# A change to a kernel

A Trainium2 kernel in raw Bass. Each change is traced through the code before it is run; then its result is given, and at the end why.

## The inputs

From the reference program:

~~~python
kernel_name = 'mk_lm_tower_d1_tok_ids768_r4_78b94b'
~~~

The reference program's inputs, by name, type and shape:

~~~text
x: int32 [16, 128]
mask_BS_i1_0: int32 [16, 128]
L0_tok_word_emb: float32 [50257, 192]
L0_tok_pos_emb: float32 [512, 192]
L0_tok_type_emb: float32 [2, 192]
L0_tok_ln_gamma: float32 [192]
L0_tok_ln_beta: float32 [192]
L0_attn_w_qkv: float32 [576, 192]
L0_attn_w_proj: float32 [192, 192]
L0_attn_b_proj: float32 [192]
L0_ffn_Wsc: float32 [192, 4]
L0_ffn_bsc: float32 [4]
L0_ffn_W1c: float32 [4, 192, 768]
L0_ffn_b1c: float32 [4, 768]
L0_ffn_W2c: float32 [4, 768, 192]
L0_ffn_b2c: float32 [4, 192]
L0_ffn_Wsu: float32 [192, 4]
L0_ffn_bsu: float32 [4]
L0_ffn_W1u: float32 [4, 192, 768]
L0_ffn_b1u: float32 [4, 768]
L0_ffn_W2u: float32 [4, 768, 192]
L0_ffn_b2u: float32 [4, 192]
~~~

## The kernel

This version passes the check below. Parts that the changes do not touch are left out, as marked.

~~~python
from contextlib import ExitStack
import concourse.bass as bass
from concourse import mybir
F32 = mybir.dt.float32
F16 = mybir.dt.float16
BF16 = mybir.dt.bfloat16
I32 = mybir.dt.int32
ALU = mybir.AluOpType
ACT = mybir.ActivationFunctionType
AX = mybir.AxisListType.X
ds = bass.ds
P = 128
SEQS = 16
NT = SEQS
N = NT * P
D = 192
D2 = D - P
DX = 2 * P
HEADS = 12
HD = D // HEADS
RG = 4
CH = HEADS // RG
QC = CH * P
F = 768
FC = F // P
E = 4
# ... lines 27 to 29 left out
TT = TC + TU
EPS = 1e-5
XS = 2.0 ** 11
QS = 2.0 ** 4
VS = 2.0 ** -3
GS = 2.0 ** 6
UN = 1.0 / (XS * XS)
SCORE = HD ** -0.5 / (QS * QS)
TIE = 2.0 ** -28
WE = 2 * F + FC * D
def upto(engine, semaphore, count):
    if not isinstance(count, int) or count > 0:
        engine.wait_ge(semaphore, count)
def alone(engine, passed):
    engine.sem_inc(passed, 1)
def within(i, n):
    return not isinstance(i, int) or 0 <= i < n
def build(nc, ids, types, word, pos, type_emb, gamma, beta, wqkvp, b_proj,
          wr, br, wexp, b1, b2, xrows, prow_dram, out):
    with ExitStack() as ctx:
        def sb(name, shape, dt):
            return ctx.enter_context(nc.sbuf_tensor(name, shape, dt))
        def sem(name):
            return ctx.enter_context(nc.semaphore(name))
        ident = sb("ident", [P, P], F32)
        before = sb("before", [P, P], F16)
        ones = sb("ones", [P, P], F16)
        low_rows = sb("low_rows", [P, 1], F32)
        low_heads_i = sb("low_heads_i", [P, 1], I32)
        low_heads = sb("low_heads", [P, 1], F32)
        minus_half = sb("minus_half", [P, 1], F32)
        iota_s = sb("iota_s", [P, P], F32)
# ... lines 62 to 68 stand in the diff
        ty = sb("ty", [P, 2, D], F32)
# ... lines 70 to 72 left out
        wr_sb = sb("wr_sb", [P, 2, 2 * E], F32)
# ... lines 74 to 76 left out
        AC = 2 * QC + D + D
        w_hi = sb("w_hi", [P, AC], F16)
        w_lo = sb("w_lo", [P, AC], F16)
        w_mix = sb("w_mix", [P, AC], F16)
        w_tmp = sb("w_tmp", [P, AC], F16)
# ... lines 82 to 87 stand in the diff
        h = sb("h", [P, 2, D], F32)
        hb = sb("hb", [P, 4, D], F32)
        stats = sb("stats", [P, 3, 6], F32)
        mv = sb("mv", [P, 3, 2], F32)
        vare = sb("vare", [P, 3, 1], F32)
        rstd = sb("rstd", [P, 3, 1], F32)
        xn = sb("xn", [P, 2, DX], F32)
        att = sb("att", [P, DX], F32)
        t_hi = sb("t_hi", [P, 2 * DX], F16)
        t_lo = sb("t_lo", [P, 2 * DX], F16)
# ... lines 98 to 101 left out
        v_sb = sb("v_sb", [P, 2, HEADS, HD + 1], F32)
        rawmax = sb("rawmax", [P, RG, CH], F32)
        negmax = sb("negmax", [P, RG, CH], F32)
        probs = sb("probs", [P, RG, CH, P], F32)
        probs_t = sb("probs_t", [P, RG, CH, P], F32)
# ... lines 107 to 113 stand in the diff
        lg = sb("lg", [P, R2, E], F32)
# ... lines 115 to 123 left out
        scale = sb("scale", [P, R2], F32)
# ... lines 125 to 150 left out
        st = stage[:, :, :].rearrange("p a n -> p (a n)")
# ... lines 152 to 158 left out
        experts = sb("experts", [1, TT], I32)
        idx_in = sb("idx_in", [P, TT], I32)
        idx_out = sb("idx_out", [P, TT], I32)
        slot_scale = sb("slot_scale", [P, TT], F32)
        now_in = sb("now_in", [P, 2, 1], I32)
        now_out = sb("now_out", [P, 2, 1], I32)
        act = st[:, N // 2:N // 2 + 2 * F].rearrange("p (a f) -> p a f", a=2)
        act_hi = st[:, N // 2 + 2 * F:N // 2 + 3 * F].bitcast(F16).rearrange("p (a f) -> p a f", a=2)
        hs = h2[:, :, :].rearrange("p t d -> p (t d)")
        act_lo = hs[:, 0:F].bitcast(F16).rearrange("p (a f) -> p a f", a=2)
        xg = hs[:, F:F + 2 * DX].rearrange("p (a d) -> p a d", a=2)
        xg_hi = hs[:, F + 2 * DX:F + 3 * DX].bitcast(F16).rearrange("p (a d) -> p a d", a=2)
        xg_lo = hs[:, F + 3 * DX:F + 4 * DX].bitcast(F16).rearrange("p (a d) -> p a d", a=2)
        yb = hs[:, F + 4 * DX:F + 4 * DX + D]
        y = hs[:, F + 4 * DX + D:F + 4 * DX + 3 * D].rearrange("p (a d) -> p a d", a=2)
        bank = ctx.enter_context(nc.psum_tensor("bank", [P, 8, 512], F32))
        T_BANK, Q_BANK = 6, 7
        s_ids, s_small, s_wqkv, s_biases = sem("s_ids"), sem("s_small"), sem("s_wqkv"), sem("s_biases")
        s_exp = [sem("s_exp0"), sem("s_exp1")]
        s_word = sem("s_word")
        s_out0, s_x = sem("s_out0"), sem("s_x")
        s_pm_st, s_pm_ld = sem("s_pm_st"), sem("s_pm_ld")
        s_gather, s_scatter = sem("s_gather"), sem("s_scatter")
        s_const, s_pconst, s_types, s_pt = sem("s_const"), sem("s_pconst"), sem("s_types"), sem("s_pt")
        s_dconst = sem("s_dconst")
        s_whi, s_wsplit, s_ehi, s_esplit = sem("s_whi"), sem("s_wsplit"), sem("s_ehi"), sem("s_esplit")
        s_warm = sem("s_warm")
        s_past_dve, s_past_pool, s_past_sp = sem("s_past_dve"), sem("s_past_pool"), sem("s_past_sp")
        s_tsel, s_e0, s_e = sem("s_tsel"), sem("s_e0"), sem("s_e")
# ... lines 188 to 190 left out
        s_rs = [sem(f"s_rs{n}") for n in range(3)]
        s_h1, s_hg, s_h, s_hb, s_xn = sem("s_h1"), sem("s_hg"), sem("s_h"), sem("s_hb"), sem("s_xn")
        s_T, s_Thi, s_Tlo = sem("s_T"), sem("s_Thi"), sem("s_Tlo")
        s_Q, s_K, s_VY = sem("s_Q"), sem("s_K"), sem("s_VY")
        s_qlow, s_q, s_khi, s_klo = sem("s_qlow"), sem("s_q"), sem("s_khi"), sem("s_klo")
        s_v, s_h2 = sem("s_v"), sem("s_h2")
        s_S = [sem(f"s_S{r}") for r in range(RG)]
        s_max, s_nmax = sem("s_max"), sem("s_nmax")
        s_P = [sem(f"s_P{r}") for r in range(RG)]
        s_PT = [sem(f"s_PT{r}") for r in range(RG)]
        s_PTe = [sem(f"s_PTe{r}") for r in range(RG)]
        s_O, s_rd, s_att = sem("s_O"), sem("s_rd"), sem("s_att")
        s_xn2 = sem("s_xn2")
        s_X2, s_x2t, s_L, s_lg = sem("s_X2"), sem("s_x2t"), sem("s_L"), sem("s_lg")
# ... lines 205 to 207 left out
        s_route = sem("s_route")
        s_pmc, s_pmT, s_pmt = sem("s_pmc"), sem("s_pmT"), sem("s_pmt")
        s_less, s_cnt = sem("s_less"), sem("s_cnt")
        s_now_in, s_now_out = sem("s_now_in"), sem("s_now_out")
# ... lines 212 to 214 left out
        s_ghi, s_glo = sem("s_ghi"), sem("s_glo")
# ... lines 216 to 233 stand in the diff
                    if t in (0, TC):
                        engine.wait_ge(s_route, 1 + (t == TC))
                    first = max(t - 1, 0)
# ... lines 237 to 254 left out
                one(t)
# ... lines 256 to 262 stand in the diff
                sp.dma_start(ty[:, n, :], type_emb[n:n + 1, :].broadcast_to([P, D])).then_inc(s_small, 16)
# ... lines 264 to 291 stand in the diff
            sp.dma_start(prow[:, :], prow_dram.unsqueeze(0).broadcast_to([P, N])).then_inc(s_pm_ld, 16)
            sp.wait_ge(s_pm_ld, 16)
# ... lines 294 to 305 stand in the diff
                               base=0, pattern=[[1, P]], channel_multiplier=-1).then_inc(s_const, 1)
            pool.wait_ge(s_const, 3)
            pool.memset(low_rows[P // 2:P, :], XS).then_inc(s_const, 1)
# ... lines 309 to 311 left out
            pool.tensor_tensor(pos_sb[:, :], pos_sb[:, :], ty[:, 0, :], ALU.add).then_inc(s_pt, 1)
            pool.tensor_tensor(ty[:, 1, :], ty[:, 1, :], ty[:, 0, :], ALU.subtract).then_inc(s_pt, 1)
            pool.tensor_copy(types_f[:, :], types_sb[:, :]).then_inc(s_types, 1)
# ... lines 315 to 366 stand in the diff
            pool.iota(iota_t[:, :], pattern=[[1, TC]], base=0, channel_multiplier=0,
                      allow_small_or_imprecise_dtypes=True).then_inc(s_const, 1)
            pool.iota(token1[:, :], pattern=[[P, NT]], base=1, channel_multiplier=1,
                      allow_small_or_imprecise_dtypes=True).then_inc(s_const, 1)
            pool.affine_select(out=tie[:, :], in_=tie[:, :], compare_op=ALU.is_ge, fill=TIE,
                               base=N - P, pattern=[[-1, 2 * N - P]], channel_multiplier=1).then_inc(s_dconst, 1)
            pool.wait_ge(s_x, 16 * NT)
            pool.wait_ge(s_out0, 16 * NT)
            def tiles(t, par, e, ranks=False):
                g = t + 2
                if within(g, TT):
                    if isinstance(g, int) and g in (0, TC):
# ... lines 379 to 385 stand in the diff
                        out=xg[:, par, :], out_offset=None, in_=xrows,
                        in_offset=bass.IndirectOffsetOnAxis(ap=now_in[:, par, :], axis=0)).then_inc(s_gather, 16)
                o, opar = t - 2, par
                if within(o, TT):
# ... lines 390 to 394 left out
                    pool.indirect_dma_start(
                        out=out, out_offset=bass.IndirectOffsetOnAxis(ap=now_out[:, opar, :], axis=0),
                        in_=y[:, opar, :], in_offset=None, bounds_check=N - 1, oob_is_err=False,
                        compute_op=ALU.add).then_inc(s_scatter, 16)
            slot_steps(pool, tiles, {})
            pool.wait_ge(s_scatter, 16 * TT)
        @block.scalar
# ... lines 402 to 423 stand in the diff
                                                   bias=negmax[:, r, c:c + 1], scale=SCORE)
                        ins.then_inc(s_P[r], 1)
                def evac_pt(r):
                    if within(i, NT):
                        act_e.wait_ge(s_PT[r], i + 1)
# ... lines 429 to 443 stand in the diff
                    act_e.activation(q_low[:, :], bank[:, Q_BANK, 0:QC], ACT.Copy,
                                     scale=low_heads[:, :]).then_inc(s_qlow, 1)
# ... lines 446 to 458 stand in the diff
            act_e.wait_ge(s_pmT, 1)
            act_e.activation(pmt[:, :], bank[0:NT, 2, 0:P], ACT.Copy).then_inc(s_pmt, 1)
            act_e.activation(q_low[0:1, 0:1], ident[0:1, 0:1], ACT.Gelu).then_inc(s_warm, 1)
# ... lines 462 to 480 left out
        def _(dve):
            stt = dve.scalar_tensor_tensor
            dve.wait_ge(s_const, 5)
            dve.tensor_scalar(low_heads_i[:, :], low_heads_i[:, :], HD, None, ALU.bitwise_and).then_inc(s_r, 1)
            dve.wait_ge(s_r, 1)
            dve.memset(v_sb[:, :, :, HD:HD + 1], 1.0).then_inc(s_v, 1)
# ... lines 487 to 505 stand in the diff
            def body(i, par):
                j, k = i + 2, i + 1
                def maxima(r):
                    if within(i, NT):
                        dve.wait_ge(s_S[r], i + 1)
                        dve.tensor_reduce(rawmax[:, r, :],
                                          bank[:, r, 0:QC].rearrange("p (c k) -> p c k", c=CH),
# ... lines 513 to 549 stand in the diff
                    stt(out=q_sb[:, 1 - par, :], in0=bank[:, Q_BANK, 0:QC], scalar=UN * QS, in1=q_low[:, :],
                        op0=ALU.mult, op1=ALU.subtract).then_inc(s_q, 1)
# ... lines 552 to 602 stand in the diff
                count[0] += 1
                ins.then_inc(s_r, 1)
                dve.wait_ge(s_r, count[0])
            dve.wait_ge(s_lg, NT)
# ... lines 607 to 742 left out
        def _(pe):
            pe.wait_ge(s_const, 5)
            pe.wait_ge(s_wsplit, 2)
            def five(out_ap, terms):
                for n, (lhs, rhs) in enumerate(terms):
                    ins = pe.matmul(out_ap, lhs, rhs, start=(n == 0), stop=(n == 4))
                return ins
# ... lines 750 to 756 stand in the diff
                    for r in range(RG):
                        upto(pe, s_P[r], i)
                        rows = slice(32 * r, 32 * r + 32)
                        for c in range(CH):
                            cols = slice(c * P, (c + 1) * P)
                            pe.matmul(bank[:, r, cols], q_sb[rows, par, cols], k_hi[rows, par, cols],
                                      start=True, stop=False)
# ... lines 764 to 785 stand in the diff
                        for c in range(CH):
                            hi, lo, mix = parts(base + c * P, P)
                            ins = five(bank[:, b, c * P:(c + 1) * P],
# ... lines 789 to 851 stand in the diff
            pe.transpose(bank[0:NT, 2, 0:P], pm_c[:, :], ident[:, :]).then_inc(s_pmT, 1)
# ... lines 853 to 857 left out
            def invert(u):
                n_t = TC if u == 0 else TU
                pe.wait_ge(s_perm, u + 1)
                at = bank[:, 7, 256:256 + 2 * n_t].rearrange("p (a t) -> p a t", a=2)
                for n in range(NT):
                    ins = pe.matmul(at, oh_s[:, n, :], oh_m[:, n, :, 0:n_t], start=(n == 0), stop=(n == NT - 1))
# ... lines 864 to 870 stand in the diff
                if within(t + 1, TT):
# ... lines 872 to 922 left out
def kernel(**inputs):
# ... lines 924 to 928 left out
    laid = {}
# ... lines 930 to 942 left out
    laid["wqkvp"] = halves(np.concatenate(twice + [w[:, 2 * D:], a["L0_attn_w_proj"].T], axis=1))
    wr = np.concatenate([a["L0_ffn_Wsc"], a["L0_ffn_Wsu"]], axis=1)
    laid["wr"] = halves(wr).transpose(1, 0, 2)
# ... lines 946 to 954 stand in the diff
    arrays, args = {}, []
    for name in _ORDER:
        arrays[f"in_{name}"] = np.ascontiguousarray(laid[name])
        args.append(nc.dram_tensor(f"in_{name}", laid[name].shape, mb.dt.from_np(laid[name].dtype),
                                   kind="ExternalInput").ap())
    args.append(nc.dram_tensor("xrows", (N, DX), mb.dt.float32).ap())
# ... lines 961 to 965 left out
~~~

## The check

Each version is built for the chip and then run in the instruction-level simulator with its race detector on. The run must end, and the outputs must be finite and agree with the reference within bounds. A version can fail by a data race, a semaphore race, a deadlock, NaN or inf, wrong values, a read of memory that it has not written, or a refusal by the build. The simulator fills memory that was never written with NaN and refuses most reads of bytes that still belong to an earlier tile.

## Change 1, to the kernel above

~~~diff
--- before.py
+++ after.py
@@ -62,7 +62,7 @@
         iota_t = sb("iota_t", [P, TC], F32)
         token1 = sb("token1", [P, NT], F32)
         tie = sb("tie", [P, 2 * N - P], BF16)
-        ids_sb = sb("ids_sb", [P, NT], I32)
+        ids_sb = sb("ids_sb", [P, NT + 1], I32)
         types_sb = sb("types_sb", [P, NT], I32)
         types_f = sb("types_f", [P, NT], F32)
         pos_sb = sb("pos_sb", [P, D], F32)
@@ -82,6 +82,7 @@
         stage = sb("stage", [P, 2, WE], F32)
         e_hi = sb("e_hi", [P, 2 * E, WE], F16)
         e_lo = sb("e_lo", [P, 2 * E, WE], F16)
+        piece_cols = ((0, 2 * F), (2 * F, WE))
         we = sb("we", [P, 2, D], F32)
         tsel = sb("tsel", [P, D], F32)
         h1 = sb("h1", [P, D], F32)
@@ -107,7 +108,7 @@
         rden = sb("rden", [P, HEADS, 1], F32)
         h2 = sb("h2", [P, NT, D], F32)
         xn2 = sb("xn2", [P, 2, DX], F32)
-        x2t = sb("x2t", [P, DX], F32)
+        x2t = sb("x2t", [P, 2, P], F32)
         logits = sb("logits", [P, NT, 2 * E], F32)
         R2 = NT * 2
         top = sb("top", [P, R2], F32)
@@ -216,18 +217,25 @@
         s_Y, s_yb, s_y = sem("s_Y"), sem("s_yb"), sem("s_y")
         N_CONST = 8
         wide = lambda t: t.rearrange("p t d -> p (t d)")
+        all_hi, all_lo = wide(e_hi[:, :, :]), wide(e_lo[:, :, :])
         def steps(engine, body):
-            for i in range(-2, 3):
+            for i in range(-2, 5):
                 body(i, i % 2)
-            with engine.Fori(3, NT - 4, 2) as i:
+            with engine.Fori(5, NT - 4, 2) as i:
                 body(i, 1)
                 body(i + 1, 0)
-            for i in range(NT - 3, NT + 2):
+            for i in range(NT - 3, NT + 5):
                 body(i, i % 2)
+        def has_piece(i):
+            return within(i + 2, 4 * E)
+        def piece_at(i, par, tensor):
+            a, b = piece_cols[par]
+            return tensor[:, ds((i + 2 - par) * (WE // 2) + a, b - a)]
         def slot_steps(engine, body, after, looked_up=None):
             def lookup(first, n):
                 return nc.values_load_multi_w_load_instructions(
-                    experts[0:1, ds(first, n)], engines=[looked_up], min_val=0, max_val=2 * E - 1)[1]
+                    experts[0:1, ds(first, n)], engines=[looked_up], min_val=0, max_val=2 * E - 1,
+                    skip_runtime_bounds_check_because="a count of E - 1 comparisons, plus 0 or E")[1]
             def one(t, **kw):
                 e = (None, None)
                 if looked_up and 0 <= t <= TT:
@@ -256,7 +264,7 @@
         block = ctx.enter_context(nc.Block())
         @block.sync
         def _(sp):
-            sp.dma_start(ids_sb[:, :], ids).then_inc(s_ids, 16)
+            sp.dma_start(ids_sb[:, 0:NT], ids).then_inc(s_ids, 16)
             sp.dma_start(types_sb[:, :], types).then_inc(s_small, 16)
             sp.dma_start(pos_sb[:, :], pos).then_inc(s_small, 16)
             for n in range(2):
@@ -264,28 +272,32 @@
             sp.dma_start(gamma_sb[:, :], gamma.broadcast_to([P, D])).then_inc(s_small, 16)
             sp.dma_start(beta_sb[:, :], beta.broadcast_to([P, D])).then_inc(s_small, 16)
             sp.dma_start(bproj_sb[:, :], b_proj.broadcast_to([P, D])).then_inc(s_small, 16)
-            sp.dma_start(stage[:, 0, 0:AC], wqkvp[0]).then_inc(s_wqkv, 16)
-            sp.dma_start(stage[:, 1, 0:AC], wqkvp[1]).then_inc(s_wqkv, 16)
+            sp.dma_start(st[:, 0:AC], wqkvp[0]).then_inc(s_wqkv, 16)
+            sp.dma_start(st[:, AC:2 * AC], wqkvp[1]).then_inc(s_wqkv, 16)
             sp.dma_start(wr_sb[:, :, :], wr).then_inc(s_biases, 16)
             sp.dma_start(br_sb[:, :], br.broadcast_to([P, 2 * E])).then_inc(s_biases, 16)
             sp.dma_start(b1_sb[:, :, :], b1).then_inc(s_biases, 16)
             sp.dma_start(wide(b2_sb[:, :, :]), b2.broadcast_to([P, 2 * E * D])).then_inc(s_biases, 16)
-            for e in range(2 * E):
-                upto(sp, s_wsplit, 2)
-                upto(sp, s_esplit, e - 1)
-                sp.dma_start(stage[:, e % 2, :], wexp[e]).then_inc(s_exp[e % 2], 16)
-            def store(b):
-                sp.wait_ge(s_h2, b + 1)
-                alone(sp, s_past_sp)
-                sp.dma_start(out[ds(b * P, P), :], wide(h2[:, ds(b, 1), :])).then_inc(s_out0, 16)
-                sp.wait_ge(s_xn2, 2 * b + 2)
-                alone(sp, s_past_sp)
-                upto(sp, s_x, 16 * b)
-                alone(sp, s_past_sp)
-                sp.dma_start(xrows[ds(b * P, P), :], wide(xn2[:, ds(b % 2, 1), :])).then_inc(s_x, 16)
-            store(0)
-            with sp.Fori(1, NT) as b:
-                store(b)
+            def load_piece(i, par):
+                a, b = piece_cols[par]
+                sp.dma_start(stage[:, 1, a:b], piece_at(i, par, wexp)).then_inc(s_exp[par], 16)
+            load_piece(-2, 0)
+            def body(i, par):
+                if has_piece(i + 1):
+                    upto(sp, s_esplit, i + 2)
+                    alone(sp, s_past_sp)
+                    load_piece(i + 1, 1 - par)
+                if within(i - 2, NT):
+                    b = i - 2
+                    sp.wait_ge(s_h2, b + 1)
+                    alone(sp, s_past_sp)
+                    sp.dma_start(out[ds(b * P, P), :], wide(h2[:, ds(b, 1), :])).then_inc(s_out0, 16)
+                    sp.wait_ge(s_xn2, 2 * b + 2)
+                    alone(sp, s_past_sp)
+                    upto(sp, s_x, 16 * b)
+                    alone(sp, s_past_sp)
+                    sp.dma_start(xrows[ds(b * P, P), :], xn2[:, par, :]).then_inc(s_x, 16)
+            steps(sp, body)
             sp.wait_ge(s_pmt, 1)
             sp.dma_start(prow_dram.rearrange("(i p) -> i p", p=P), pmt[:, :]).then_inc(s_pm_st, 16)
             sp.wait_ge(s_pm_st, 16)
@@ -294,12 +306,13 @@
         @block.gpsimd
         def _(pool):
             pool.wait_ge(s_ids, 16)
+            pool.memset(ids_sb[:, NT:], 0).then_inc(s_pconst, 1)
             pool.memset(minus_half[:, :], -0.5).then_inc(s_const, 1)
             pool.memset(ident[:, :], 0.0).then_inc(s_pconst, 1)
             pool.memset(ones[:, :], 1.0).then_inc(s_pconst, 1)
             pool.memset(tie[:, :], 0.0).then_inc(s_pconst, 1)
             pool.memset(low_rows[:, :], 0.0).then_inc(s_pconst, 1)
-            pool.wait_ge(s_pconst, 4)
+            pool.wait_ge(s_pconst, 5)
             pool.affine_select(out=ident[:, :], in_=ident[:, :], compare_op=ALU.not_equal, fill=1.0,
                                base=0, pattern=[[-1, P]], channel_multiplier=1).then_inc(s_const, 1)
             pool.affine_select(out=before[:, :], in_=ones[:, :], compare_op=ALU.is_gt, fill=0.0,
@@ -315,52 +328,72 @@
             pool.wait_ge(s_const, 1)
             pool.wait_ge(s_pt, 2)
             pool.wait_ge(s_types, 1)
-            def embed_ahead(j, par):
-                if isinstance(j, int) and j >= NT:
-                    return
-                upto(pool, s_word, j * 16)
-                upto(pool, s_e, j - 1)
+            def gather_word(j, par):
                 pool.tensor_copy(now_in[:, par, :], ids_sb[:, ds(j, 1)]).then_inc(s_now_in, 1)
                 pool.wait_ge(s_now_in, j + 1)
                 alone(pool, s_past_pool)
                 pool.indirect_dma_start(
                     out=we[:, par, :], out_offset=None, in_=word,
                     in_offset=bass.IndirectOffsetOnAxis(ap=now_in[:, par, :], axis=0)).then_inc(s_word, 16)
+            def embed(j, par):
+                upto(pool, s_e, j)
+                pool.tensor_tensor(tsel[:, :], ty[:, 1, :], types_f[:, ds(j, 1)].broadcast_to([P, D]),
+                                   ALU.mult).then_inc(s_tsel, 1)
+                pool.wait_ge(s_word, 16 * (j + 1))
+                pool.tensor_tensor(we[:, par, :], we[:, par, :], pos_sb[:, :], ALU.add).then_inc(s_e0, 1)
+                pool.wait_ge(s_tsel, j + 1)
+                pool.wait_ge(s_e0, j + 1)
+                pool.tensor_tensor(we[:, par, :], we[:, par, :], tsel[:, :], ALU.add).then_inc(s_e, 1)
             def rstd_of(n, count):
                 pool.wait_ge(s_mv[n], count)
                 alone(pool, s_past_pool)
                 pool.tensor_scalar(vare[:, n, :], mv[:, n, 1:2], EPS, None, ALU.add).then_inc(s_ve[n], 1)
                 pool.wait_ge(s_ve[n], count)
                 pool.tensor_tensor(rstd[:, n, :], vare[:, n, :], minus_half[:, :], ALU.pow).then_inc(s_rs[n], 1)
-            embed_ahead(0, 0)
+            def centred(to, source, n, count, done):
+                pool.wait_ge(s_rs[n], count)
+                alone(pool, s_past_pool)
+                for lo, hi, at in ((0, D, 0), (P, D, D)):
+                    pool.tensor_scalar(to[:, at:at + hi - lo], source(lo, hi), mv[:, n, 0:1], rstd[:, n, :],
+                                       ALU.subtract, ALU.mult).then_inc(done, 1)
+            gather_word(0, 0)
+            embed(0, 0)
+            gather_word(1, 1)
             def body(i, par):
                 j = i + 2
                 if within(j, NT):
-                    upto(pool, s_e, j)
-                    pool.wait_ge(s_word, 16 * (j + 1))
-                    pool.tensor_tensor(tsel[:, :], ty[:, 1, :], types_f[:, ds(j, 1)].broadcast_to([P, D]),
-                                       ALU.mult).then_inc(s_tsel, 1)
-                    pool.tensor_tensor(we[:, par, :], we[:, par, :], pos_sb[:, :], ALU.add).then_inc(s_e0, 1)
-                    pool.wait_ge(s_tsel, j + 1)
-                    pool.wait_ge(s_e0, j + 1)
-                    pool.tensor_tensor(we[:, par, :], we[:, par, :], tsel[:, :], ALU.add).then_inc(s_e, 1)
-                    if within(j + 1, NT) and not (isinstance(j, int) and j + 1 >= NT):
-                        upto(pool, s_h1, j)
-                        embed_ahead(j + 1, 1 - par)
                     rstd_of(0, j + 1)
+                    pool.wait_ge(s_rs[0], j + 1)
+                    upto(pool, s_hg, j)
+                    alone(pool, s_past_pool)
+                    pool.tensor_scalar(h1[:, :], we[:, par, :], mv[:, 0, 0:1], rstd[:, 0, :], ALU.subtract,
+                                       ALU.mult).then_inc(s_h1, 1)
                     pool.wait_ge(s_h1, j + 1)
-                    upto(pool, s_hb, j)
+                    upto(pool, s_hb, j - 1)
                     upto(pool, s_xn, 2 * (j - 1))
                     pool.tensor_tensor(h[:, par, :], h1[:, :], gamma_sb[:, :], ALU.mult).then_inc(s_hg, 1)
                     pool.wait_ge(s_hg, j + 1)
                     pool.tensor_tensor(h[:, par, :], h[:, par, :], beta_sb[:, :], ALU.add).then_inc(s_h, 1)
+                if within(j + 1, NT):
+                    embed(j + 1, 1 - par)
+                if within(j + 2, NT + 1):
+                    gather_word(j + 2, par)
+                if within(j, NT):
+                    rstd_of(1, j + 1)
+                    upto(pool, s_T, j - 1)
+                    alone(pool, s_past_pool)
+                    centred(xn[:, par, :], lambda lo, hi: h[:, par, lo:hi], 1, j + 1, s_xn)
                     pool.wait_ge(s_h, j + 1)
                     upto(pool, s_h2, j - 3)
                     pool.tensor_tensor(wide(hb[:, ds(j % 4, 1), :]), h[:, par, :], bproj_sb[:, :],
                                        ALU.add).then_inc(s_hb, 1)
-                    rstd_of(1, j + 1)
-                if within(i - 1, NT):
-                    rstd_of(2, i)
+                if within(i - 2, NT):
+                    rstd_of(2, i - 1)
+                    upto(pool, s_X2, i - 3)
+                    alone(pool, s_past_pool)
+                    upto(pool, s_x, 16 * (i - 3))
+                    alone(pool, s_past_pool)
+                    centred(xn2[:, par, :], lambda lo, hi: wide(h2[:, ds(i - 2, 1), lo:hi]), 2, i - 1, s_xn2)
             steps(pool, body)
             pool.iota(iota_s[:, :], pattern=[[1, P]], base=0, channel_multiplier=0,
                       allow_small_or_imprecise_dtypes=True).then_inc(s_const, 1)
@@ -379,7 +412,7 @@
                         pool.wait_ge(s_route, 1 + (g == TC))
                     upto(pool, s_gather, 16 * g)
                     pool.tensor_copy(now_in[:, par, :], idx_in[:, ds(g, 1)]).then_inc(s_now_in, 1)
-                    pool.wait_ge(s_now_in, NT + g + 1)
+                    pool.wait_ge(s_now_in, NT + 1 + g + 1)
                     upto(pool, s_XT, g - 1)
                     alone(pool, s_past_pool)
                     pool.indirect_dma_start(
@@ -402,22 +435,15 @@
         def _(act_e):
             act_e.wait_ge(s_wqkv, 32)
             act_e.wait_ge(s_const, 5)
-            act_e.activation(w_hi[:, :], stage[:, 0, 0:AC], ACT.Copy, scale=XS).then_inc(s_whi, 1)
-            act_e.activation(w_tmp[:, :], stage[:, 1, 0:AC], ACT.Copy, scale=low_rows[:, :]).then_inc(s_whi, 1)
-            for e in range(2 * E):
-                act_e.wait_ge(s_exp[e % 2], 16 * (e // 2 + 1))
-                act_e.activation(e_hi[:, e, 0:F], stage[:, e % 2, 0:F], ACT.Copy, scale=XS).then_inc(s_ehi, 1)
-                act_e.activation(e_hi[:, e, F:2 * F], stage[:, e % 2, F:2 * F], ACT.Copy,
-                                 scale=low_rows[:, :]).then_inc(s_ehi, 1)
-                act_e.activation(e_hi[:, e, 2 * F:WE], stage[:, e % 2, 2 * F:WE], ACT.Copy,
-                                 scale=XS).then_inc(s_ehi, 1)
+            act_e.activation(w_hi[:, :], st[:, 0:AC], ACT.Copy, scale=XS).then_inc(s_whi, 1)
+            act_e.activation(w_tmp[:, :], st[:, AC:2 * AC], ACT.Copy, scale=low_rows[:, :]).then_inc(s_whi, 1)
             act_e.activation(q_low[0:1, 0:1], ident[0:1, 0:1], ACT.Exp).then_inc(s_warm, 1)
             act_e.wait_ge(s_warm, 1)
             act_e.wait_ge(s_dconst, 1)
             def body(i, par):
                 def exps(r):
                     if within(i, NT):
-                        act_e.wait_ge(s_nmax, 4 * i + r + 1)
+                        act_e.wait_ge(s_nmax, 2 * i + r // 2 + 1)
                         upto(act_e, s_PT[r], i)
                         for c in range(CH):
                             ins = act_e.activation(probs[:, r, c, :], bank[:, r, c * P:(c + 1) * P], ACT.Exp,
@@ -429,15 +455,17 @@
                         upto(act_e, s_O, i)
                         act_e.activation(probs_t[:, r, :, :].rearrange("p c k -> p (c k)"),
                                          bank[:, 4 + r % 2, 0:QC], ACT.Copy).then_inc(s_PTe[r], 1)
+                if has_piece(i):
+                    act_e.wait_ge(s_exp[par], 8 * (i + 2 - par) + 16)
+                    to, (a, b) = piece_at(i, par, all_hi), piece_cols[par]
+                    if par == 0:
+                        act_e.activation(piece_at(i, par, all_hi)[:, 0:F], stage[:, 1, 0:F], ACT.Copy, scale=XS)
+                        act_e.activation(piece_at(i, par, all_hi)[:, F:2 * F], stage[:, 1, F:2 * F], ACT.Copy,
+                                         scale=low_rows[:, :]).then_inc(s_ehi, 1)
+                    else:
+                        act_e.activation(to, stage[:, 1, a:b], ACT.Copy, scale=XS).then_inc(s_ehi, 1)
                 exps(0)
                 exps(1)
-                if within(i + 1, NT + 2):
-                    n = i + 2
-                    act_e.wait_ge(s_T, n)
-                    upto(act_e, s_VY, n - 1)
-                    lo, hi = (0 if within(i + 1, NT) else DX), (2 * DX if within(i - 1, NT) else DX)
-                    act_e.activation(t_hi[:, lo:hi], bank[:, T_BANK, lo:hi], ACT.Copy, scale=XS).then_inc(s_Thi, 1)
-                exps(2)
                 if within(i + 1, NT):
                     act_e.wait_ge(s_Q, i + 2)
                     upto(act_e, s_q, i + 1)
@@ -446,13 +474,21 @@
                     act_e.wait_ge(s_K, i + 2)
                     act_e.activation(k_hi[:, 1 - par, :], bank[:, T_BANK, 0:QC], ACT.Copy,
                                      scale=UN * QS).then_inc(s_khi, 1)
+                exps(2)
+                evac_pt(0)
+                evac_pt(1)
                 exps(3)
-                evac_pt(0)
                 evac_pt(2)
-                if within(i - 2, NT):
-                    act_e.wait_ge(s_X2, i - 1)
-                    upto(act_e, s_L, i - 2)
-                    act_e.activation(x2t[:, :], bank[:, T_BANK, 0:DX], ACT.Copy).then_inc(s_x2t, 1)
+                evac_pt(3)
+                if within(i - 3, NT):
+                    act_e.wait_ge(s_X2, i - 2)
+                    upto(act_e, s_L, i - 3)
+                    act_e.activation(x2t[:, :, :], bank[:, 4:6, QC:QC + P], ACT.Copy).then_inc(s_x2t, 1)
+                if within(i + 2, NT + 3):
+                    act_e.wait_ge(s_T, i + 3)
+                    upto(act_e, s_VY, i + 2)
+                    lo, hi = (0 if within(i + 2, NT) else DX), (2 * DX if within(i - 1, NT) else DX)
+                    act_e.activation(t_hi[:, lo:hi], bank[:, T_BANK, lo:hi], ACT.Copy, scale=XS).then_inc(s_Thi, 1)
             steps(act_e, body)
             act_e.wait_ge(s_r, 3)
             act_e.activation(ex[:, :, :], lg[:, :, :], ACT.Exp).then_inc(s_ex, 1)
@@ -487,19 +523,18 @@
             dve.wait_ge(s_v, 1)
             dve.tensor_scalar(low_heads[:, :], low_heads_i[:, :], UN * QS / HD, None, ALU.mult).then_inc(s_dconst, 1)
             dve.wait_ge(s_whi, 1)
-            stt(out=w_lo[:, :], in0=stage[:, 0, 0:AC], scalar=XS, in1=w_hi[:, :], op0=ALU.mult,
+            stt(out=w_lo[:, :], in0=st[:, 0:AC], scalar=XS, in1=w_hi[:, :], op0=ALU.mult,
                 op1=ALU.subtract).then_inc(s_wsplit, 1)
             dve.wait_ge(s_whi, 2)
-            stt(out=w_mix[:, :], in0=stage[:, 1, 0:AC], scalar=XS, in1=w_tmp[:, :], op0=ALU.mult,
+            stt(out=w_mix[:, :], in0=st[:, AC:2 * AC], scalar=XS, in1=w_tmp[:, :], op0=ALU.mult,
                 op1=ALU.subtract).then_inc(s_wsplit, 1)
-            for e in range(2 * E):
-                dve.wait_ge(s_ehi, 3 * (e + 1))
-                stt(out=e_lo[:, e, :], in0=stage[:, e % 2, :], scalar=XS, in1=e_hi[:, e, :],
-                    op0=ALU.mult, op1=ALU.subtract).then_inc(s_esplit, 1)
-            def norm_stats(n, source, ready, count):
+            def bn_stats(n, source, ready, count):
                 dve.wait_ge(ready, count)
                 alone(dve, s_past_dve)
                 dve.bn_stats(out=stats[:, n, :], in_=source).then_inc(s_st[n], 1)
+            def bn_aggr(n, count, used, used_count):
+                upto(dve, used, used_count)
+                alone(dve, s_past_dve)
                 dve.wait_ge(s_st[n], count)
                 alone(dve, s_past_dve)
                 dve.bn_aggr(out=mv[:, n, :], in_=stats[:, n, :]).then_inc(s_mv[n], 1)
@@ -513,37 +548,35 @@
                                           AX, ALU.max, negate=True).then_inc(s_max, 1)
                 def scaled(r):
                     if within(i, NT):
-                        dve.wait_ge(s_max, 4 * i + r + 1)
-                        upto(dve, s_P[r], i)
-                        dve.tensor_scalar(negmax[:, r, :], rawmax[:, r, :], SCORE, None,
+                        dve.wait_ge(s_max, 4 * i + r + 2)
+                        upto(dve, s_P[r + 1], i)
+                        dve.tensor_scalar(negmax[:, r:r + 2, :], rawmax[:, r:r + 2, :], SCORE, None,
                                           ALU.mult).then_inc(s_nmax, 1)
-                def evac_pt(r):
-                    if within(i, NT):
-                        dve.wait_ge(s_PT[r], i + 1)
-                        upto(dve, s_O, i)
-                        dve.tensor_copy(probs_t[:, r, :, :].rearrange("p c k -> p (c k)"),
-                                        bank[:, 4 + r % 2, 0:QC]).then_inc(s_PTe[r], 1)
+                if within(j, NT):
+                    bn_stats(0, we[:, par, :], s_e, j + 1)
+                    bn_aggr(0, j + 1, s_h1, j)
+                if within(i - 1, NT):
+                    dve.wait_ge(s_O, i)
+                    o = bank[:, Q_BANK, 0:HEADS * (HD + 1)].rearrange("p (h e) -> p h e", h=HEADS)
+                    dve.reciprocal(rden[:, :, :], o[:, :, HD:HD + 1]).then_inc(s_rd, 1)
+                if within(i - 5, NT):
+                    dve.wait_ge(s_L, i - 4)
+                    dve.tensor_copy(wide(logits[:, ds(i - 5, 1), :]),
+                                    bank[:, Q_BANK, QC:QC + 2 * E]).then_inc(s_lg, 1)
+                if within(i - 1, NT):
+                    dve.wait_ge(s_rd, i)
+                    dve.wait_ge(s_T, i + 2)
+                    for h0, at in ((0, 0), (P // HD, D)):
+                        n = HEADS - h0
+                        dve.tensor_tensor(att[:, at:at + n * HD].rearrange("p (h e) -> p h e", h=n),
+                                          o[:, h0:HEADS, 0:HD], rden[:, h0:HEADS, :].broadcast_to([P, n, HD]),
+                                          ALU.mult).then_inc(s_att, 1)
                 maxima(0)
                 maxima(1)
                 scaled(0)
-                scaled(1)
-                if within(j, NT):
-                    norm_stats(0, we[:, par, :], s_e, j + 1)
-                if within(i + 1, NT + 2):
-                    n = i + 2
-                    dve.wait_ge(s_Thi, n)
-                    lo, hi = (0 if within(i + 1, NT) else DX), (2 * DX if within(i - 1, NT) else DX)
-                    stt(out=t_lo[:, lo:hi], in0=bank[:, T_BANK, lo:hi], scalar=XS, in1=t_hi[:, lo:hi],
-                        op0=ALU.mult, op1=ALU.subtract).then_inc(s_Tlo, 1)
                 maxima(2)
                 maxima(3)
                 scaled(2)
-                scaled(3)
-                if within(j, NT):
-                    dve.wait_ge(s_rs[0], j + 1)
-                    upto(dve, s_hg, j)
-                    dve.tensor_scalar(h1[:, :], we[:, par, :], mv[:, 0, 0:1], rstd[:, 0, :], ALU.subtract,
-                                      ALU.mult).then_inc(s_h1, 1)
                 if within(k, NT):
                     dve.wait_ge(s_qlow, k + 1)
                     upto(dve, s_S[RG - 1], k - 1)
@@ -552,51 +585,34 @@
                     dve.wait_ge(s_khi, k + 1)
                     stt(out=k_lo[:, 1 - par, :], in0=bank[:, T_BANK, 0:QC], scalar=UN * QS,
                         in1=k_hi[:, 1 - par, :], op0=ALU.mult, op1=ALU.subtract).then_inc(s_klo, 1)
-                evac_pt(1)
-                if within(k, NT + 2):
+                if within(j, NT):
+                    bn_stats(1, h[:, par, :], s_h, j + 1)
+                if within(k, NT + 3):
                     dve.wait_ge(s_VY, i + 2)
                 if within(k, NT):
                     upto(dve, s_O, i)
                     dve.tensor_scalar(v_sb[:, 1 - par, :, 0:HD],
                                       bank[:, Q_BANK, 0:D].rearrange("p (h e) -> p h e", h=HEADS),
                                       UN * VS, None, ALU.mult).then_inc(s_v, 1)
-                if within(i - 1, NT):
-                    dve.wait_ge(s_hb, i)
-                    stt(out=wide(h2[:, ds(i - 1, 1), :]), in0=bank[:, Q_BANK, D:2 * D], scalar=UN / VS,
-                        in1=wide(hb[:, ds((i - 1) % 4, 1), :]), op0=ALU.mult, op1=ALU.add).then_inc(s_h2, 1)
-                    norm_stats(2, wide(h2[:, ds(i - 1, 1), :]), s_h2, i)
+                if within(i - 2, NT):
+                    dve.wait_ge(s_hb, i - 1)
+                    stt(out=wide(h2[:, ds(i - 2, 1), :]), in0=bank[:, Q_BANK, D:2 * D], scalar=UN / VS,
+                        in1=wide(hb[:, ds((i - 2) % 4, 1), :]), op0=ALU.mult, op1=ALU.add).then_inc(s_h2, 1)
                 if within(j, NT):
-                    norm_stats(1, h[:, par, :], s_h, j + 1)
-                evac_pt(3)
-                if within(i - 1, NT):
-                    dve.wait_ge(s_rs[2], i)
-                    upto(dve, s_X2, i - 2)
-                    upto(dve, s_x, 16 * (i - 2))
-                    for lo, hi, at in ((0, D, 0), (P, D, D)):
-                        dve.tensor_scalar(xn2[:, 1 - par, at:at + hi - lo],
-                                          wide(h2[:, ds(i - 1, 1), lo:hi]), mv[:, 2, 0:1], rstd[:, 2, :],
-                                          ALU.subtract, ALU.mult).then_inc(s_xn2, 1)
-                if within(j, NT):
-                    dve.wait_ge(s_rs[1], j + 1)
-                    upto(dve, s_T, j - 1)
-                    for lo, hi, at in ((0, D, 0), (P, D, D)):
-                        dve.tensor_scalar(xn[:, par, at:at + hi - lo], h[:, par, lo:hi], mv[:, 1, 0:1],
-                                          rstd[:, 1, :], ALU.subtract, ALU.mult).then_inc(s_xn, 1)
+                    bn_aggr(1, j + 1, s_xn, 2 * j)
                 if within(i - 2, NT):
-                    dve.wait_ge(s_L, i - 1)
-                    dve.tensor_copy(wide(logits[:, ds(i - 2, 1), :]),
-                                    bank[:, T_BANK, DX:DX + 2 * E]).then_inc(s_lg, 1)
-                if within(i, NT):
-                    dve.wait_ge(s_O, i + 1)
-                    o = bank[:, Q_BANK, 0:HEADS * (HD + 1)].rearrange("p (h e) -> p h e", h=HEADS)
-                    dve.reciprocal(rden[:, :, :], o[:, :, HD:HD + 1]).then_inc(s_rd, 1)
-                    dve.wait_ge(s_rd, i + 1)
-                    upto(dve, s_T, i + 1)
-                    for h0, at in ((0, 0), (P // HD, D)):
-                        n = HEADS - h0
-                        dve.tensor_tensor(att[:, at:at + n * HD].rearrange("p (h e) -> p h e", h=n),
-                                          o[:, h0:HEADS, 0:HD], rden[:, h0:HEADS, :].broadcast_to([P, n, HD]),
-                                          ALU.mult).then_inc(s_att, 1)
+                    bn_stats(2, wide(h2[:, ds(i - 2, 1), :]), s_h2, i - 1)
+                    bn_aggr(2, i - 1, s_xn2, 2 * (i - 2))
+                if has_piece(i):
+                    dve.wait_ge(s_ehi, i + 3)
+                    a, b = piece_cols[par]
+                    stt(out=piece_at(i, par, all_lo), in0=stage[:, 1, a:b], scalar=XS,
+                        in1=piece_at(i, par, all_hi), op0=ALU.mult, op1=ALU.subtract).then_inc(s_esplit, 1)
+                if within(j, NT + 3):
+                    dve.wait_ge(s_Thi, i + 3)
+                    lo, hi = (0 if within(j, NT) else DX), (2 * DX if within(i - 1, NT) else DX)
+                    stt(out=t_lo[:, lo:hi], in0=bank[:, T_BANK, lo:hi], scalar=XS, in1=t_hi[:, lo:hi],
+                        op0=ALU.mult, op1=ALU.subtract).then_inc(s_Tlo, 1)
             steps(dve, body)
             count = [1]
             def own(ins):
@@ -750,7 +766,7 @@
             def parts(col, n):
                 return w_hi[:, col:col + n], w_lo[:, col:col + n], w_mix[:, col:col + n]
             def body(i, par):
-                k = i + 1
+                j, k = i + 2, i + 1
                 if within(i, NT):
                     pe.wait_ge(s_q, i + 1)
                     pe.wait_ge(s_klo, i + 1)
@@ -764,22 +780,10 @@
                             ins = pe.matmul(bank[:, r, cols], q_sb[rows, par, cols], k_lo[rows, par, cols],
                                             start=False, stop=True)
                         ins.then_inc(s_S[r], 1)
-                if within(k, NT + 2):
-                    upto(pe, s_lg, i - 2)
-                    if within(k, NT):
-                        pe.wait_ge(s_xn, 2 * k + 2)
-                        for a in range(2):
-                            ins = pe.transpose(bank[:, T_BANK, a * P:(a + 1) * P],
-                                               xn[:, 1 - par, a * P:(a + 1) * P], ident[:, :])
-                    if within(i - 1, NT):
-                        pe.wait_ge(s_att, 2 * i)
-                        for a in range(2):
-                            ins = pe.transpose(bank[:, T_BANK, DX + a * P:DX + (a + 1) * P],
-                                               att[:, a * P:(a + 1) * P], ident[:, :])
-                    ins.then_inc(s_T, 1)
+                if within(k, NT):
                     pe.wait_ge(s_Tlo, i + 2)
-                if within(k, NT):
                     upto(pe, s_att, 2 * i)
+                    upto(pe, s_lg, i - 4)
                     x0h, x1h = t_hi[:, 0:P], t_hi[:, P:DX]
                     x0l, x1l = t_lo[:, 0:P], t_lo[:, P:DX]
                     for base, b, done in ((0, Q_BANK, s_Q), (QC, T_BANK, s_K)):
@@ -789,63 +793,89 @@
                                        ((hi, x0h), (lo, x0h), (hi, x0l), (mix, x1h), (mix, x1l)))
                         ins.then_inc(done, 1)
                 def transposes(r):
-                    pe.wait_ge(s_P[r], i + 1)
-                    if r < 2:
-                        upto(pe, s_PTe[r + 2], i)
-                    else:
-                        pe.wait_ge(s_PTe[r - 2], i + 1)
-                    for c in range(CH):
-                        ins = pe.transpose(bank[:, 4 + r % 2, c * P:(c + 1) * P], probs[:, r, c, :], ident[:, :])
-                    ins.then_inc(s_PT[r], 1)
+                    if within(i, NT):
+                        pe.wait_ge(s_P[r], i + 1)
+                        if r < 2:
+                            upto(pe, s_PTe[r + 2], i)
+                            upto(pe, s_x2t, i - 3)
+                        else:
+                            pe.wait_ge(s_PTe[r - 2], i + 1)
+                    elif within(i - 3, NT):
+                        pe.wait_ge(s_PTe[r], NT)
+                        upto(pe, s_x2t, i - 3)
+                    if r >= 2 and within(i - 3, NT):
+                        upto(pe, s_xn2, 2 * (i - 2))
+                        a = r - 2
+                        ins = pe.transpose(bank[:, 4 + a, QC:QC + P], xn2[:, 1 - par, a * P:(a + 1) * P], ident[:, :])
+                        if a == 1:
+                            ins.then_inc(s_X2, 1)
+                    if within(i, NT):
+                        for c in range(CH):
+                            ins = pe.transpose(bank[:, 4 + r % 2, c * P:(c + 1) * P], probs[:, r, c, :],
+                                               ident[:, :])
+                        ins.then_inc(s_PT[r], 1)
                 def weighted(r):
-                    pe.wait_ge(s_PTe[r], i + 1)
-                    for c in range(CH):
-                        hd = RG * c + r
-                        ins = pe.matmul(bank[:, Q_BANK, hd * (HD + 1):(hd + 1) * (HD + 1)], probs_t[:, r, c, :],
-                                        v_sb[:, par, hd, :], start=True, stop=True)
-                    return ins
+                    if within(i, NT):
+                        pe.wait_ge(s_PTe[r], i + 1)
+                        for c in range(CH):
+                            hd = RG * c + r
+                            ins = pe.matmul(bank[:, Q_BANK, hd * (HD + 1):(hd + 1) * (HD + 1)],
+                                            probs_t[:, r, c, :], v_sb[:, par, hd, :], start=True, stop=True)
+                        if r == RG - 1:
+                            ins.then_inc(s_O, 1)
                 if within(i, NT):
                     transposes(0)
                     transposes(1)
-                if within(k, NT + 2):
+                if within(k, NT + 3):
                     ins = None
                     if within(k, NT):
                         pe.wait_ge(s_q, k + 1)
                         hi, lo, mix = parts(2 * QC, D)
                         ins = five(bank[:, Q_BANK, 0:D],
                                    ((x0h, hi), (x0h, lo), (x0l, hi), (x1h, mix), (x1l, mix)))
-                    if within(i - 1, NT):
+                    else:
+                        pe.wait_ge(s_Tlo, i + 2)
+                        pe.wait_ge(s_att, 2 * min(i, NT))
+                        pe.wait_ge(s_lg, i - 4)
+                    if within(i - 2, NT):
                         a0h, a1h = t_hi[:, DX:DX + P], t_hi[:, DX + P:]
                         a0l, a1l = t_lo[:, DX:DX + P], t_lo[:, DX + P:]
                         hi, lo, mix = parts(2 * QC + D, D)
                         ins = five(bank[:, Q_BANK, D:2 * D],
                                    ((a0h, hi), (a0h, lo), (a0l, hi), (a1h, mix), (a1l, mix)))
                     ins.then_inc(s_VY, 1)
-                if within(i - 2, NT):
-                    if within(k, NT):
-                        pe.wait_ge(s_klo, k + 1)
-                    upto(pe, s_lg, i - 2)
-                    upto(pe, s_xn2, 2 * (i - 1))
-                    for a in range(2):
-                        ins = pe.transpose(bank[:, T_BANK, a * P:(a + 1) * P],
-                                           xn2[:, par, a * P:(a + 1) * P], ident[:, :])
-                    ins.then_inc(s_X2, 1)
-                if within(i, NT):
-                    pe.wait_ge(s_v, i + 2)
+                if within(i, NT) or within(i - 4, NT):
                     if within(k, NT):
                         pe.wait_ge(s_v, k + 2)
-                    upto(pe, s_h2, i)
-                    weighted(0)
-                    transposes(2)
-                    weighted(1)
-                    transposes(3)
-                    weighted(2)
-                    weighted(3).then_inc(s_O, 1)
-                if within(i - 2, NT):
-                    pe.wait_ge(s_x2t, i - 1)
-                    pe.matmul(bank[:, T_BANK, DX:DX + 2 * E], x2t[:, 0:P], wr_sb[:, 0, :], start=True, stop=False)
-                    pe.matmul(bank[:, T_BANK, DX:DX + 2 * E], x2t[0:D2, P:DX], wr_sb[0:D2, 1, :],
-                              start=False, stop=True).then_inc(s_L, 1)
+                    elif within(i, NT):
+                        pe.wait_ge(s_v, i + 2)
+                    upto(pe, s_h2, min(i - 1, NT) if isinstance(i, int) else i - 1)
+                if within(i - 4, NT):
+                    pe.wait_ge(s_x2t, i - 3)
+                    upto(pe, s_lg, i - 4)
+                    at = bank[:, Q_BANK, QC:QC + 2 * E]
+                    pe.matmul(at, x2t[:, 0, :], wr_sb[:, 0, :], start=True, stop=False)
+                    pe.matmul(at, x2t[0:D2, 1, :], wr_sb[0:D2, 1, :], start=False, stop=True).then_inc(s_L, 1)
+                weighted(0)
+                transposes(2)
+                weighted(1)
+                transposes(3)
+                if within(j, NT + 3):
+                    upto(pe, s_klo, min(i + 2, NT) if isinstance(i, int) else i + 2)
+                    upto(pe, s_Tlo, i + 2)
+                    if within(j, NT):
+                        pe.wait_ge(s_xn, 2 * j + 2)
+                        for a in range(2):
+                            ins = pe.transpose(bank[:, T_BANK, a * P:(a + 1) * P],
+                                               xn[:, par, a * P:(a + 1) * P], ident[:, :])
+                    if within(i - 1, NT):
+                        pe.wait_ge(s_att, 2 * i)
+                        for a in range(2):
+                            ins = pe.transpose(bank[:, T_BANK, DX + a * P:DX + (a + 1) * P],
+                                               att[:, a * P:(a + 1) * P], ident[:, :])
+                    ins.then_inc(s_T, 1)
+                weighted(2)
+                weighted(3)
             pe.wait_ge(s_biases, 16 * 4)
             steps(pe, body)
             pe.wait_ge(s_pmc, 1)
@@ -864,7 +894,7 @@
                 ins.then_inc(s_inv, 1)
             counts(0)
             invert(0)
-            pe.wait_ge(s_esplit, 2 * E)
+            pe.wait_ge(s_esplit, 4 * E)
             pe.wait_ge(s_route, 1)
             pe.wait_ge(s_pmt, 1)
             def tiles(t, par, e, ranks=False):
@@ -946,9 +976,9 @@
     laid["br"] = np.concatenate([a["L0_ffn_bsc"], a["L0_ffn_bsu"]])[None]
     w1 = np.concatenate([a["L0_ffn_W1c"], a["L0_ffn_W1u"]])
     w2 = np.concatenate([a["L0_ffn_W2c"], a["L0_ffn_W2u"]])
-    laid["wexp"] = np.stack([
+    laid["wexp"] = np.concatenate([
         np.concatenate([*halves(w1[e]), w2[e].reshape(FC, P, D).transpose(1, 0, 2).reshape(P, FC * D)], axis=1)
-        for e in range(2 * E)])
+        for e in range(2 * E)], axis=1)
     laid["b1"] = np.concatenate([a["L0_ffn_b1c"], a["L0_ffn_b1u"]]).reshape(2 * E, FC, P).transpose(2, 0, 1)
     laid["b2"] = np.concatenate([a["L0_ffn_b2c"], a["L0_ffn_b2u"]]).reshape(1, 2 * E * D)
     nc = bacc.Bacc("TRN2", target_bir_lowering=False, num_devices=1)
~~~

### Trace

1. The hunks, in order.
- `ids_sb` gains a column; `piece_cols` is new; `x2t` becomes [P,2,P].
- `steps` runs -2..4, a loop 5..12, then 13..20. `has_piece`, `piece_at`, `all_hi`, `all_lo` are new. The lookup gets a keyword.
- SP: `wqkvp` goes to `st[:, 0:2*AC]`; expert weights come in 16 pieces through `stage[:, 1]`; stores move into `steps`.
- Pool: memset of ids column 16, `s_pconst` 5, `gather_word`, `embed`, `centred`; h1, xn and xn2 move to Pool; the later `s_now_in` count gains 1.
- ACT: pieces, new order, all four `evac_pt`, x2t from banks 4:6, `t_hi` last.
- DVE: paired `scaled`, `bn_stats`/`bn_aggr`, logits from bank 7, pieces, `t_lo` last.
- PE: T transposes at the body's end, X2 in banks 4 and 5, logits in bank 7, `s_esplit` 16.
- Host: `wexp` concatenated to [P, 8*WE].

2. Loop limits. In `Fori` every `within` is true, so each must hold for 5..12. `within(j, NT)`: j at most 14. `has_piece(i + 1)`: 12+3=15 < 16. `within(i - 5, NT)`: i=5 gives 0. `within(j + 2, NT + 1)`: 12+4=16 < 17. All hold. `min(i, NT)` is reached only for integer i.

3. Pieces. WE=2688 and WE//2=1344. Piece p=i+2 lands at (p/2)*2688 when even, and at ((p-1)/2)*2688+1536 when odd. AC=1152, so `wqkvp` fills st columns 0..2303, below `stage[:, 1]` at 2688. Does a load overwrite unread data? Piece p waits `upto(sp, s_esplit, i + 2)`, p-1 splits, which covers piece p-2 of the same columns. ACT's `8 * (i + 2 - par) + 16` is 16 for p=0 and 1, 32 for p=2 and 3, 128 for p=15. DVE's `s_ehi` i+3 equals p+1; for even p the increment sits on the second ACTIVATE, and the Trainium skill's PSUM page calls the ScalarE queue strict FIFO. The final total is 16=4*E. Closed.

4. Pool norms. At i=-2: embed(0) gives `s_e` 1, DVE's bn gives `s_mv[0]` 1, then h1 and h. embed(1) follows, and gather 2 goes into we[0] after `s_h1` 1. In general gather j+2 follows h1(j), and its statistics preceded `s_mv[0]`. `bn_aggr` waits for the old readers: `s_h1` j, `s_xn` 2j, `s_xn2` 2(i-2). xn waits `s_T` j-1, whose transpose read xn(j-2). hb(j) waits `s_h2` j-3, covering hb(j-4). xn2 waits `s_X2` i-3 and `s_x` 16(i-3), covering tile i-4 in the same slot. Can `bn_stats(2)` overwrite stats still being read? DVE waits on its own later `s_rd` through i=16; at 17 `s_VY` 19 follows `s_Tlo` 19, which comes after that read. Closed.

5. The T bank. T at body i raises `s_T` to i+3, from 1 at -2 to 19 at 16. ACT waits i+3 and `s_VY` i+2, so `t_hi` is replaced after VY(i) used it. DVE waits `s_Thi` i+3. PE's next body waits `s_Tlo` i+2 in its own index. K overwrites bank 6 after `s_Tlo`; T overwrites it after `s_klo` min(i+2,16). At i=14, j=16 drops xn and `lo` becomes DX; at i=16 only att(15) remains. The bounds agree on all three engines.

6. Bank 7. Q uses 0:384, V 0:192, Y 192:384, O 0:204, logits 384:392. Q waits `s_att` 2i and `s_lg` i-4, the readers of O(i-1) and logits(i-5). VY waits `s_q` k+1. O overlaps Y in 192:204, but `s_h2` i-1 and `s_v` k+2 come first. The logits matmuls also follow those waits. At i=15..17 the else branch waits `s_Tlo`, `s_att` 2*min(i,16) and `s_lg`; at 17 these are 19, 32, 13, and DVE body 17 gives logits 12, count 13. DVE reads logits before `s_att`, so the same-bank overlap is fenced.

7. Banks 4 and 5. X2 sits in 384:512, beside PT in 0:384. PE writes X2 after `s_PTe[0]` or `[1]`; ACT reads both after evac_pt(3) and `s_X2` i-2. The next transposes(0) and (1) wait `s_x2t` i-3 in their index, which is that read. At 16, 17, 18 the `elif` waits PTe[2], PTe[3] of 16 and x2t 13, 14, 15. xn2[1-par] is tile i-3, with `s_xn2` 2(i-2). The D2=64 rows of block 1 hold features 128..191. Sound.

8. Softmax. `scaled(0)` waits 4i+2 maxima and P[1]; `scaled(2)` waits 4i+4 and P[3]. Four exps wait 2i+1, 2i+1, 2i+2, 2i+2. Right.

9. Deadlock. In a middle body, PE QK needs DVE att, which needs the previous O and T. ACT exps 0,1 and q_low let tr0, tr1 and VY run; DVE v, h2, aggr1 need VY; Pool xn needs aggr1; PE T needs xn; Thi and Tlo need T. Evacuations 0,1 precede tr2, tr3; evacuations 2,3 precede w2, w3. DVE aggr2 needs xn2 from Pool's previous body. `s_hb` i-1 is two bodies old. No cycle. At i=20 DVE copies logits 15, making `s_lg` 16; PE issued that matmul at 19.

10. The seventeenth gather. `gather_word(16, 0)` at i=12 reads ids column 16, set by the memset under `s_pconst` 5, so the index is 0. It writes we[0], which no embed reads. `s_now_in` reaches 17, matching `NT + 1 + g + 1`. Is its completion awaited? The last `s_word` wait printed is embed(15), 256; 272 is never awaited. At g=0 Pool rewrites `now_in[:, 0, :]`, the gather's offsets. Does a wait order that? `s_route`, `s_x`, `s_out0` do not follow `s_word`. The DMA page says Q7 code computes SWDGE descriptors, so the offsets are needed when they are built, on the queue that later runs the copy; the GPSIMD page assigns each core its own partitions for ordinary work but says consecutive Pool instructions are no barrier. Completion is therefore not proved by a semaphore; the rewrite is many tiles later. The suspicion stays open, dependent on how the detector books offset reads.

11. Operands. Pool touches only SBUF; its scalar pointers are fp32 [P,1]. x2t's size is unchanged, ids grows 4 bytes. The lookup keyword is the builder's matter.

12. Weighing. Counts, banks and slots close from first to last body. The riskiest access is the offset rewrite after the unawaited seventeenth gather, possible as a reported race but not certain. A pass is the likelier forecast.

Verdict before the run: it passes the check (chance of passing: 66 in 100).

### Result

The version failed with a data race.

~~~text
RaceCondition: Single-core race (core 0)
WRITE(now_in) without proper synchronization with prior op READ(now_in) that updates s_word to 272, but this WRITE only waited on s_word >= 256.
Prior Instruction I-754 :  PL DMACopy out=[dt.float32@we_set:[[384, 128], [1, 192]]] in=[dt.float32@in_word_set:[[192, 50257], [1, 192]], dt.int32@now_in_set:[[2, 128], [1, 1]], R[Pool_last_index_752]] queue=qPoolDynamic mode=Copy oob_is_err=True cce_op=AluOpType.bypass single_packet=False ant_dge_precooked=False  update:S[s_word]+=16
Current Instruction I-909 :  PL TensorCopy wait:S[s_route]>=1 out=[dt.int32@now_in_set:[[2, 128], [1, 1]]] in=[dt.int32@idx_in_set:[[34, 128], [1, 1]]]  update:S[s_now_in]++1
~~~

## Trying a fix

Step 10 found it: the seventeenth gather raises `s_word` to 272, I-754, while the `now_in` copy I-909 follows only the 256 of `embed(15)`. One wait for 16 * (NT + 1) before `slot_steps` orders that rewrite and keeps the uniform loop.

~~~diff
--- before.py
+++ after.py
@@ -404,4 +404,5 @@
             pool.affine_select(out=tie[:, :], in_=tie[:, :], compare_op=ALU.is_ge, fill=TIE,
                                base=N - P, pattern=[[-1, 2 * N - P]], channel_multiplier=1).then_inc(s_dconst, 1)
+            pool.wait_ge(s_word, 16 * (NT + 1))
             pool.wait_ge(s_x, 16 * NT)
             pool.wait_ge(s_out0, 16 * NT)
~~~

Seventeen gathers raise `s_word` by 16 each, so 272 is reached and is the final count; the wait cannot hang. Each earlier wait on `s_word` precedes the next gather in Pool order, so no increment is miscounted. The copy at g=0 then follows the last read of `now_in`. The remaining risk is a second race in the tile phase that this report hid, since the check stopped at the first tile's copy. Chance of passing: 85 in 100.

The patched version passed the check.

The pass confirms that the reported race is gone and that no second one lay behind it; the patched version was not run on a chip. The patch cures the fault by a real completion wait. It keeps all seventeen gathers and gives up only the overlap of the last one with Pool's tile slots. The wait could also stand before the first `now_in` copy in `tiles`, at g=0.

## Why change 1 failed

A DMA's offset tensor may be rewritten only after a wait or an explicit drain that orders the rewrite after that DMA's full count; the Trainium skill's DMA page says that only the full increment means that the data has landed. Before the change `embed_ahead` stopped at NT, so the last embed's wait covered every gather.

On a chip (not run) harm is not expected by the code: gather 16 fills `we[:, 0, :]`, which no later printed line reads, and a replaced offset would likely be a row index for `xrows` (N = 2048 rows), inside the word table's 50257.

The trace in hindsight. Step 10 reached the exact pair and did not finish. It left the suspicion open, "dependent on how the detector books offset reads", and step 12 demoted it to "possible", forecasting a pass. It let distance on the queue ("many tiles later") weigh against a missing completion wait.

The printed code spoke against that. In the passing kernel each rewrite of a `now_in` slot in the embedding phase followed `upto(pool, s_word, j * 16)`. The later slots likewise use `upto(pool, s_gather, 16 * g)`, which waits for nothing at g=0. Only gather 16 lacked a wait, and the count is the same on every schedule.

Step 10 also noted that no embed reads the gathered row but did not use it to separate the chip's risk from the checker's. Step 9's "two bodies old" is a miscount without effect: `s_hb` at i-1 means hb(i-2), which Pool writes in its body i-4, four bodies back. The trace named no second fault, and the run of the patched version showed none.

To carry over. When a prefetch loop is extended by one indirect DMA that has no consumer, compare the value to which that DMA brings its semaphore with the largest value waited for before its offset buffer is reused. A shortfall (here 256 against 272), where no other wait or explicit drain follows that DMA's completion, is a race to this checker, however far apart the two instructions are.
